# A change to a kernel

A Trainium2 kernel in raw Bass. Each change is traced through the code before it is run; then its result is given, and at the end why.

## The inputs

From the reference program:

~~~python
kernel_name = 'mk_decoder_preln_d1_seqx_r8_6c8fbd'
~~~

The reference program's inputs, by name, type and shape:

~~~text
x: float32 [2, 512, 128]
ctx_1024: float32 [2, 32, 128]
L0_attn_W_qkv: float32 [128, 384]
L0_attn_b_qkv: float32 [384]
L0_attn_W_out: float32 [128, 128]
L0_attn_b_out: float32 [128]
L0_attn_rel_emb_k: float32 [129, 8]
L0_attn_rel_emb_v: float32 [129, 8]
L0_xattn_conv_w: float32 [4, 128, 128]
L0_xattn_conv_b: float32 [128]
L0_ffn_Wq: float32 [128, 128]
L0_ffn_Wk_c: float32 [128, 32]
L0_ffn_Wv_c: float32 [128, 32]
L0_ffn_Wk: float32 [32, 128]
L0_ffn_Wv: float32 [32, 128]
L0_ffn_Wo: float32 [128, 128]
L0_ffn_W_shared_in: float32 [128, 512]
L0_ffn_W_shared_out: float32 [256, 128]
L0_ffn_W1_shared: float32 [128, 512]
L0_ffn_W2_experts: float32 [8, 256, 128]
L0_ffn_Wg_gate: float32 [128, 2]
L0_ffn_We_gate: float32 [128, 8]
L0_ffn_group_bias: float32 [2]
L0_ffn_expert_bias: float32 [8]
L0_ffn_norm1_w: float32 [128]
L0_ffn_norm2_w: float32 [128]
~~~

## The kernel

This version passes the check below. Parts that the changes do not touch are left out, as marked.

~~~python
from contextlib import ExitStack
import concourse.bass as bass
from concourse import mybir
F32 = mybir.dt.float32
BF16 = mybir.dt.bfloat16
ALU = mybir.AluOpType
ACT = mybir.ActivationFunctionType
AX_X = mybir.AxisListType.X
P = 128
B, S, D, H = 2, 512, 128, 16
HD = D // H
NT = B * S // P
IT = S // P
TOK = B * S
R = 64
SLOTS = 6
KR = HD * SLOTS
PR = 64 + KR
Q_PARTS = (0, 1, 2, 0, 0, 1)
K_PARTS = (0, 0, 0, 1, 2, 1)
EXT = 512
ZERO = 255
VW = HD + 1
DC, HID, NE, NG = 32, 256, 8, 2
EPG = NE // NG
LN_EPS, RMS_EPS = 1e-5, 1e-6
Q_SCALE = float(HD) ** -0.5
Q = 64
STEPS = S // Q
CH = 8
BB = 16
XB = (3, 7)
V_ACT = (0, 1, 2, 3)
V_DVE = tuple(q for q in range(4) if q not in V_ACT)
LEAD = 28
SILU_FIRST = 2
HID_FIRST = 3
FIRST_BIAS = 24
HI_AT = 0
M_LEAD = 4
CTX, RATE = 32, 4
CONV = CTX // RATE
C_BQ, C_BK, C_LO, C_HI = range(4)
R_BV, R_LO, R_HI, R_BOUT, R_CONV, R_N1, R_N2 = range(7)
def slots_of(s):
    it, half = divmod(s, 2)
    ja = min(max(it if half else it - 1, 0), IT - 2)
    rest = [j for j in range(IT) if j not in (ja, ja + 1)]
    return [(ja, 0), (ja + 1, 0)] + [(j, 1 if j < ja else 2) for j in rest]
def shared_bank_units():
    units, count = [], {}
    def add(n, kind, args, sem, k=1):
        count[sem] = count.get(sem, 0) + k
        units.append((n, kind, args, sem, count[sem]))
    of_tile = {it: [("s", (IT * b + it, p, e)) if r is None else ("r", (IT * b + it, r, e))
                    for b in range(B) for p, r in [(p, None) for p in range(H // 2)] + [(None, r) for r in range(3)]
                    for e in range(2)] for it in range(IT)}
    plan = [(-1, u) for u in of_tile[0]] + [(-1, ("m", (0,)))]
    for it in range(1, IT):
        first = 0 if it == 1 else 2 * CH * (it - 1) - M_LEAD
        last = 2 * CH * it - M_LEAD
        us = of_tile[it]
        plan += [(first + k * (last - first) // len(us), u) for k, u in enumerate(us)] + [(last, ("m", (it,)))]
    for s_ in range(STEPS):
        plan += [(CH * (s_ + 1) + 2 + 3 * u, ("v", (s_, u))) for u in range(2)]
    for n, (kind, args) in sorted(plan, key=lambda x: x[0]):
        add(n, kind, args, {"s": "m_done", "r": "r_done", "m": "mT_ready", "v": "crel_ready"}[kind], 4 if kind == "v" else 1)
    return units
def build(nc, t):
    with ExitStack() as ctx:
        def sb(name, shape, dt=F32):
            return ctx.enter_context(nc.sbuf_tensor(name, shape, dt))
# ... lines 73 to 75 left out
        q_op = sb("q_op", [P, 2, H // 2, TOK], BF16)
# ... lines 77 to 81 left out
        ctxT = sb("ctxT", [P, CH, S])
        p_out = sb("p_out", [P, 2, 4, P])
        crel = sb("crel", [HD, Q, B * H])
        ident = sb("ident", [P, P])
# ... lines 86 to 94 left out
        m_qk = sb("m_qk", [P, NT, H])
        m_rel = sb("m_rel", [P, NT, H])
        neg_m = sb("neg_m", [P, NT, H])
# ... lines 98 to 108 left out
        neg_mT = sb("neg_mT", [H, B * P], BF16)
# ... lines 110 to 113 left out
        w_so = wide[:, 1536:1792].rearrange("p (k o) -> p k o", k=2)
        w_2 = wide[:, 1792:3840].rearrange("p (k n) -> p k n", k=2)
# ... lines 116 to 123 left out
        hid = [arena[:, 2048 * n:2048 + 2048 * n].rearrange("p (k t) -> p k t", k=2) for n in range(2)]
# ... lines 125 to 136 left out
        gsc = arena[:, 8192:9216]
        ps = ctx.enter_context(nc.psum_tensor("ps", [P, 8, 512], F32))
        units = shared_bank_units()
        names = """x_psum ld_x ld_w ld_rel ld_one ln_var ln_std ln_out xT_psum xT_ready
        q_psum k_psum v_psum f_ready cols_ready rows_ready q_split k_split lo_split hi_split lo_ready hi_ready relv_ready v_ready vf_ready
        scr_q scr_k scr_lo scr_hi scr_rel op_q op_k op_lo op_hi rel_zero rel_ready rel_split
        s_psum m_done r_psum r_done negm_ready mT_psum mT_ready m_rows pv_zero
        bias_psum bias_ready st_psum z_ready zexp_done oexp_done pv_done vrel_psum crel_ready
        crel_added ctx_ready ctx_tr ctx_norm cn_psum cn_ready y_psum x_added xb_ready
        ld_wide ld_spare ld_ctx shift_in shift1 shift_done memT_psum memT_ready comp_psum comp_ready
        x2_ready sw_ready lat_psum lat_ready q2_psum k2_psum v2_psum v2_ready rot_done part_ready rope_psum latk_psum latv_psum latk_ready latv_ready
        t_psum t_done n_ready nT_psum nT_ready n_rows n_rows_odd out_ready g_psum g_exp g_pv g_ctx g_nfree
        sq_done rms_var rms_std rms_done gate_psum g_sub g_soft e_sub e_soft gate_done a_psum silu_done hid_ready y3_psum
        y3_done sq2_done dve pool out_done v_one""".split()
        sm = {n: ctx.enter_context(nc.semaphore(n)) for n in names}
        block = ctx.enter_context(nc.Block())
        def row_of(h, b):
            return H * (h % 2) + 2 * (h // 2) + b
        def units_of(n):
            return [(k, *u[1:]) for k, u in enumerate(units) if u[0] == n]
        @block.sync
        def _(sp):
            sp.dma_start(x[:, :, :], t["x"].rearrange("b (t p) d -> p (b t) d", p=P)).then_inc(sm["ld_x"], 16)
            sp.dma_start(ident[:, :], t["ident"]).then_inc(sm["ld_w"], 16)
            sp.dma_start(w_qkv[:, :], t["w_qkv"]).then_inc(sm["ld_w"], 16)
            sp.dma_start(cols[:, 0:4], t["cols"]).then_inc(sm["ld_w"], 16)
# ... lines 163 to 165 left out
            zeros = lambda r, n: bass.AP(t["zeros"].tensor, 0, [[0, r], [1, n]])
            sp.dma_start(k_op[PR:PR + 1, :, :, :].rearrange("o a b c -> o (a b c)"), t["ones"]).then_inc(sm["ld_one"], 16)
            sp.dma_start(k_op[KR:64, :, :, :].rearrange("o a b c -> o (a b c)"), zeros(64 - KR, 3 * (H // 2) * TOK)).then_inc(sm["ld_one"], 16)
            for e, (r0, r1) in enumerate(((KR, PR), (0, 64))):
                sp.dma_start(q_op[r0:r1, e, :, :].rearrange("o b c -> o (b c)"), zeros(r1 - r0, (H // 2) * TOK)).then_inc(sm["ld_one"], 16)
            sp.dma_start(rel_k[:, :], bass.AP(t["zeros"].tensor, 0, [[0, P], [1, EXT]])).then_inc(sm["rel_zero"], 16)
            def write_parts(n, parts, done, val, scr, cols_=slice(0, TOK)):
                sp.wait_ge(sm[done], val)
                sp.dma_start(t["scr"][n][:, :, cols_], parts[:, :, cols_]).then_inc(sm[scr], 16)
            def read_rows(n, dst, scr, val, op, c0=0, w=TOK):
                sp.wait_ge(sm[scr], val)
                for e in range(2):
                    src = bass.AP(t["scr"].tensor, n * P * SLOTS * TOK + e * KR * TOK + c0,
                                  [[TOK, KR], [2 * KR * TOK, H // 2], [1, w]])
                    sp.dma_start((dst[64 * e:64 * e + KR, e] if op == "op_q" else dst[64 * e:64 * e + KR])[:, :, c0:c0 + w], src).then_inc(sm[op], 16)
            wq = lambda b: write_parts(0, parts_q, "q_split", b + 1, "scr_q", slice(b * S, b * S + S))
            wk = lambda b: write_parts(1, parts_k, "k_split", b + 1, "scr_k", slice(b * S, b * S + S))
# ... lines 183 to 195 left out
            for u in range(2):
                sp.dma_start(rel_k[64 * u:64 * u + KR, :],
                             t["scr_rel"].rearrange("d s n -> (d s) n")).then_inc(sm["rel_ready"], 16)
            rk(1)
            write_parts(3, parts_hi, "hi_split", 1, "scr_hi")
            sp.dma_start(rel_v[:, :], bass.AP(t["relv_ext"].tensor, 0, [[HD, P], [1, 384 * HD]])
                         ).then_inc(sm["relv_ready"], 16)
            read_rows(3, k_op[:, 2], "scr_hi", 16, "op_hi")
            write_parts(2, parts_lo, "lo_split", 1, "scr_lo")
            read_rows(2, k_op[:, 1], "scr_lo", 16, "op_lo")
            for it in range(IT):
                sp.wait_ge(sm["mT_ready"], it + 1)
                for e in range(2):
                    dst = q_op[PR:PR + 1, e, :, :].rearrange("o p (b t) -> o p b t", b=B)[:, :, :, it * P:it * P + P]
                    sp.dma_start(dst, neg_mT[8 * e:8 * e + 8, :].rearrange("p (b t) -> p b t", b=B)).then_inc(sm["m_rows"], 16)
            sp.wait_ge(sm["st_psum"], 2 * STEPS * CH)
            sp.dma_start(w_conv, t["w_conv"].rearrange("r i o -> i r o")).then_inc(sm["ld_wide"], 16)
            sp.dma_start(w_in[0], t["w_sin"]).then_inc(sm["ld_wide"], 16)
            sp.dma_start(w_in[1], t["w_1"]).then_inc(sm["ld_wide"], 16)
            sp.dma_start(w_so, t["w_so"].rearrange("(k i) o -> i k o", i=P)).then_inc(sm["ld_wide"], 16)
            for k in range(2):
                sp.dma_start(w_2[:, k, :].rearrange("p (e o) -> p e o", e=NE),
                             t["w_2"].rearrange("e (k i) o -> k i e o", i=P)[k]).then_inc(sm["ld_wide"], 16)
            for dst, name in ((cos, "cos"), (sin, "sin"), (w_q, "w_q"), (w_o, "w_o"), (w_kc, "w_kc"), (w_vc, "w_vc"),
                              (w_k, "w_k"), (w_v, "w_v"), (w_gate[:, 0:NG], "w_gg"), (w_gate[:, NG:], "w_ge")):
                sp.dma_start(dst, t[name]).then_inc(sm["ld_spare"], 16)
            for dst, name, n in ((b_gate[:, 0:NG], "b_gg", NG), (b_gate[:, NG:], "b_ge", NE), (tri, "tri", 16)):
                sp.dma_start(dst, bass.AP(t[name].tensor, 0, [[0, P], [1, n]])).then_inc(sm["ld_spare"], 16)
            sp.wait_ge(sm["ctx_tr"], NT)
            sp.dma_start(shifted[P - CTX:P, 3:NT:4, :], t["ctx"].rearrange("b t d -> t b d")).then_inc(sm["shift_in"], 16)
# ... lines 226 to 232 left out
            for b in range(B):
                sp.dma_start(shifted[P - CONV:P, IT * b + 1, :], comp[CONV * b:CONV * b + CONV, :]).then_inc(sm["shift_in"], 16)
            for b in range(B):
                bs = slice(b * S, b * S + S)
# ... lines 237 to 240 left out
            for n in range(B * 4):
                b, g = divmod(n, 4)
                sp.wait_ge(sm["nT_ready"], n + 1)
                for e in range(2):
                    sp.dma_start(q_op[PR:PR + 1, e, 2 * g:2 * g + 2, b * S:b * S + S],
                                 nm_T[2 * e:2 * e + 2, n % 2, :]).then_inc(sm["n_rows" if n % 2 == 0 else "n_rows_odd"], 16)
            for tt in range(NT):
                b, it = divmod(tt, IT)
# ... lines 249 to 254 left out
            def link(ins):
                chain[0] += 1
                ins.then_inc(sm["pool"], 1)
                pool.wait_ge(sm["pool"], chain[0])
# ... lines 259 to 303 left out
        def _(act):
            def ln_sqrt(n):
                act.wait_ge(sm["ln_var"], n + 1)
                act.activation(std[:, :], var[:, :], ACT.Sqrt).then_inc(sm["ln_std"], 1)
            def copy_xT(n):
                for c in range(2):
                    act.wait_ge(sm["xT_psum"], NT * n + 4 * c + 4)
                    act.activation(xnT[:, 512 * c:512 * c + 512], ps[:, c, :], ACT.Identity).then_inc(sm["xT_ready"], 1)
            ln_sqrt(0)
            copy_xT(0)
            act.wait_ge(sm["cols_ready"], 1)
            def operand(n, o, src, bias, scale, cs, done):
                act.activation(f32_of[n][:, cs], src, ACT.Identity, bias=bias, scale=scale).then_inc(sm[done], 1)
                act.activation(o[:, 0, cs], src, ACT.Identity, bias=bias, scale=scale).then_inc(sm[done], 1)
            for b in range(B):
                cs = slice(b * S, b * S + S)
# ... lines 320 to 325 left out
            act.wait_ge(sm["v_psum"], 1)
            act.activation(v_f32, ps[:, 0:2, :].rearrange("p a b -> p (a b)"), ACT.Identity).then_inc(sm["vf_ready"], 1)
            operand(2, parts_lo, k_psum, cols[:, 5:6], 1.0, slice(0, TOK), "lo_ready")
            def bias_evac(s, k):
# ... lines 330 to 334 left out
                act.activation(band[:, s % 3, :, col:col + BB],
                               ps[:, 4, :].rearrange("p (i h) -> p h i", i=BB), ACT.Identity).then_inc(sm["bias_ready"], 1)
            last_v = {u[2][0]: k for k, u in enumerate(units) if u[1] == "v"}
            def copy_units(n):
                for k, kind, a, sem, val in units_of(n):
                    if kind == "m":
                        act.wait_ge(sm["x_psum"], k + 1)
                        if a[0] >= 1:
                            act.wait_ge(sm["m_rows"], 32 * a[0])
                        act.activation(neg_mT[:, :], ps[0:H, XB[k % 2], 0:B * P], ACT.Identity).then_inc(sm[sem], 1)
                    if kind == "v" and V_ACT:
                        act.wait_ge(sm["x_psum"], k + 1)
                        s, u = a
                        if s >= 1:
                            act.wait_ge(sm["crel_added"], s)
                        for q in V_ACT:
                            i0 = 16 * q + 8 * u
                            act.activation(crel[:, i0:i0 + 8, :].rearrange("d i h -> d (i h)"), ps[32 * q:32 * q + HD, XB[k % 2], 0:256],
                                           ACT.Identity).then_inc(sm[sem], 1)
            act.wait_ge(sm["hi_split"], 1)
            for k in range(CH):
                bias_evac(0, k)
            copy_units(-1)
            act.wait_ge(sm["scr_hi"], 16)
            act.wait_ge(sm["scr_lo"], 16)
            for n in range(STEPS * CH + 2 * CH):
                s, c = divmod(n, CH)
                g, b = divmod(c, 2)
                if s < STEPS:
                    act.wait_ge(sm["st_psum"], 2 * n + 2)
                    if n >= 2:
                        act.wait_ge(sm["pv_done"], n - 1)
                    act.activation(p_out[:, n % 2, :, :].rearrange("p (a e) c -> p e a c", e=2),
                                   ps[:, (2 * n + 1) % 3, :].rearrange("p (e a c) -> p e a c", e=2, a=2), ACT.Exp
# ... lines 369 to 376 left out
            def copy_ctxn(k, tt):
                act.wait_ge(sm["cn_psum"], NT * k + tt + 1)
                act.activation(xnT[:, tt * P:tt * P + P], ps[:, 2 + tt % 2, 0:P], ACT.Identity).then_inc(sm["cn_ready"], 1)
            def tile_sqrt(n, tt):
                act.wait_ge(sm["ln_var"], 1 + NT * n + tt + 1)
                act.activation(std[:, tt:tt + 1], var[:, tt:tt + 1], ACT.Sqrt).then_inc(sm["ln_std"], 1)
# ... lines 383 to 388 left out
            def rms_sqrt(k, tt):
                act.wait_ge(sm["rms_var"], NT * k + tt + 1)
                act.activation(std[:, tt:tt + 1], var[:, tt:tt + 1], ACT.Sqrt).then_inc(sm["rms_std"], 1)
# ... lines 392 to 401 left out
            def latent(kind, b):
                act.wait_ge(sm["latk_psum" if kind == 0 else "latv_psum"], b + 1)
                act.activation(latT[kind][:, b * S:b * S + S], ps[0:DC, (4, 1)[b], :], ACT.Identity
                               ).then_inc(sm["latk_ready" if kind == 0 else "latv_ready"], 1)
            def first_part(n, b):
                act.wait_ge(sm["rot_done"], 2 * b + n + 1)
                for slot in (0, 3, 4) if n == 0 else (0, 1, 2):
                    act.activation(parts2[n][:, slot, b * S:b * S + S], f32_of[n][:, b * S:b * S + S], ACT.Identity
                                   ).then_inc(sm["part_ready"], 1)
# ... lines 411 to 441 left out
            def silu_of(n):
                act.wait_ge(sm["a_psum"], n + 1)
                if n >= 4:
                    act.wait_ge(sm["hid_ready"], n - 3)
                act.activation(silu[:, n % 4, :], ps[:, 2 * (n % 3), :], ACT.Silu).then_inc(sm["silu_done"], 1)
# ... lines 447 to 463 left out
        def _(dve):
            chain = [0]
            def link(ins):
                chain[0] += 1
                ins.then_inc(sm["dve"], 1)
                dve.wait_ge(sm["dve"], chain[0])
# ... lines 470 to 508 left out
            def take_unit(k, kind, a, sem, val):
                bank = XB[k % 2]
                if kind == "s":
                    tt, p, e = a
                    dve.wait_ge(sm["x_psum"], k + 1)
                    dve.tensor_reduce(m_qk[:, tt, 8 * e + p:8 * e + p + 1], ps[:, bank, :], AX_X, ALU.max).then_inc(sm[sem], 1)
                if kind == "r":
                    tt, r, e = a
                    nh = min(3, H // 2 - 3 * r)
                    dve.wait_ge(sm["x_psum"], k + 1)
                    dve.tensor_reduce(m_rel[:, tt, 8 * e + 3 * r:8 * e + 3 * r + nh],
                                      ps[:, bank, 0:nh * (2 * R + 1)].rearrange("p (h c) -> p h c", h=nh),
                                      AX_X, ALU.max).then_inc(sm[sem], 1)
                if kind == "m":
                    it = a[0]
                    dve.wait_ge(sm["r_done"], 12 * (it + 1))
                    dve.wait_ge(sm["m_done"], 32 * (it + 1))
                    dve.scalar_tensor_tensor(neg_m[:, it:NT:IT, :], m_qk[:, it:NT:IT, :], -1.0, m_rel[:, it:NT:IT, :],
                                             ALU.mult, ALU.subtract).then_inc(sm["negm_ready"], 1)
                if kind == "v" and V_DVE:
                    dve.wait_ge(sm["x_psum"], k + 1)
                    s, u = a
                    if s >= 1:
                        dve.wait_ge(sm["crel_added"], s)
                    for q in V_DVE:
                        i0 = 16 * q + 8 * u
                        dve.tensor_copy(crel[:, i0:i0 + 8, :].rearrange("d i h -> d (i h)"), ps[32 * q:32 * q + HD, bank, 0:256]
                                        ).then_inc(sm[sem], 1)
            def ctx_evac(s):
                dve.wait_ge(sm["crel_added"], s + 1)
                if s == 0:
                    dve.wait_ge(sm["lo_split"], 1)
                dve.tensor_copy(ctxT[:, :, Q * s:Q * s + Q], ps[:, 5 + s % 2, :].rearrange("p (c i) -> p c i", i=Q)
                                ).then_inc(sm["ctx_ready"], 1)
            for u in units_of(-1):
                if u[0] == HI_AT:
                    dve.wait_ge(sm["hi_ready"], 2)
                    split_rest(f32_of[3], parts_hi, slot_of(K_PARTS), rest_dve, "hi_split")
                    dve.wait_ge(sm["lo_ready"], 2)
                    dve.memset(ps[:, 5:7, :], 0.0).then_inc(sm["pv_zero"], 1)
                take_unit(*u)
            for n in range(STEPS * CH + 2 * CH):
                s, c = divmod(n, CH)
                g, b = divmod(c, 2)
                if c == 1 and s >= 2:
                    ctx_evac(s - 2)
                us = units_of(n)
                if s < STEPS:
                    dve.wait_ge(sm["st_psum"], 2 * n + 1)
                    if c in (0, 4):
                        dve.wait_ge(sm["bias_ready"], CH * (s + 1))
                    z = band[:, s % 3, :, :].rearrange("p (e k b) c -> p e k b c", e=2, b=B)[:, :, 2 * g:2 * g + 2, b, :]
                    dve.tensor_tensor(z, ps[:, 2 * n % 3, :].rearrange("p (e a c) -> p e a c", e=2, a=2), z, ALU.add
# ... lines 562 to 564 left out
            def ln_stats(tt):
                link(dve.bn_stats(stats[:, tt, :], x[:, tt, :]))
                link(dve.bn_aggr(mv[:, tt, :], stats[:, tt, :]))
                dve.tensor_scalar(var[:, tt:tt + 1], mv[:, tt, 1:2], LN_EPS, None, ALU.add).then_inc(sm["ln_var"], 1)
            def ln_norm(n, tt):
                dve.wait_ge(sm["ln_std"], 1 + NT * n + tt + 1)
                link(dve.reciprocal(rstd[:, tt:tt + 1], std[:, tt:tt + 1]))
                dve.tensor_scalar(xn[:, tt, :], x[:, tt, :], mv[:, tt, 0:1], rstd[:, tt:tt + 1],
                                  ALU.subtract, ALU.mult).then_inc(sm["ln_out"], 1)
            def rms_var(k, tt):
                dve.wait_ge(sm["sq_done"], NT * k + tt + 1)
                dve.tensor_scalar(var[:, tt:tt + 1], mv[:, tt, k:k + 1], 1.0 / D, RMS_EPS, ALU.mult, ALU.add).then_inc(sm["rms_var"], 1)
            def rms_out(k, tt):
                dve.wait_ge(sm["rms_std"], NT * k + tt + 1)
                link(dve.reciprocal(rstd[:, tt:tt + 1], std[:, tt:tt + 1]))
                dst, gain, done = ((xn, R_N1, "ln_out"), (shifted, R_N2, "rms_done"))[k]
                dve.scalar_tensor_tensor(dst[:, tt, :], xn[:, tt, :], rstd[:, tt:tt + 1], rows[:, gain, :], ALU.mult, ALU.mult
                                         ).then_inc(sm[done], 1)
            def attn_finish(k, dst, resid, later):
                for tt in range(NT + max(later)):
                    if tt < NT:
                        dve.wait_ge(sm["ctx_tr"], NT * k + tt + 1)
                        src = ps[:, tt % 2, :].rearrange("p (h r) -> p h r", r=32)
                        link(dve.reciprocal(rsum[:, tt % 2, :], src[:, :, HD]))
                        rs = rsum[:, tt % 2, :]
                        dve.tensor_tensor(dst[:, tt, :].rearrange("p (h d) -> p h d", d=HD), src[:, :, 0:HD],
                                          bass.AP(rs.tensor, rs.offset, [[2 * H, P], [1, H], [0, HD]]), ALU.mult
                                          ).then_inc(sm["ctx_norm"], 1)
                    if tt == 0 and k == 0:
                        dve.wait_ge(sm["xb_ready"], 1)
                    if 3 <= tt < NT + 3:
                        dve.wait_ge(sm["y_psum"], NT * k + tt - 2)
                        dve.tensor_tensor(resid[:, tt - 3, :], ps[:, 4 + (tt - 3) % 2, 0:P], resid[:, tt - 3, :], ALU.add
                                          ).then_inc(sm["x_added"], 1)
                    for lag, step in sorted(later.items()):
                        if 0 <= tt - lag < NT:
                            step(tt - lag)
            def after_add(tt):
                dve.wait_ge(sm["x_added"], tt + 1)
                ln_stats(tt)
# ... lines 605 to 644 left out
            for j in range(-LEAD, 128 + 10):
                su = j + LEAD
                if su < 128:
# ... lines 648 to 653 left out
                    if k == 15:
                        dve.wait_ge(sm["t_done"], 16 * m + 16)
                        dve.tensor_scalar(neg_m[:, IT * b:IT * b + IT, 4 * g:4 * g + 4], m_qk[:, IT * b:IT * b + IT, 4 * g:4 * g + 4],
                                          -1.0, None, ALU.mult).then_inc(sm["n_ready"], 1)
                if j >= 21 and (j - 21) % 16 == 0:
                    n = (j - 21) // 16
                    b, g = divmod(n, 4)
                    dve.wait_ge(sm["g_pv"], 4 * n + 4)
                    dve.tensor_copy(ctxT[:, 2 * g + b, :], ps[:, 6, :]).then_inc(sm["g_ctx"], 1)
            attn_finish(1, ctxn, xn, {5: lambda u: rms_var(0, u), 6: lambda u: rms_out(0, u)})
            def cut(a, n, w=1):
                v = gsc[:, a:a + NT * n * w]
                return v.rearrange("p (t n) -> p t n", n=n) if w == 1 else v.rearrange("p (t n w) -> p t n w", n=n, w=w)
            def spread(v, n):
                return bass.AP(v.tensor, v.offset, [v.ap[0], v.ap[1], [0, n]])
            def hidden(n):
                c, w, k = n // 4, (n // 2) % 2, n % 2
                dve.wait_ge(sm["silu_done"], n + 1)
                dve.tensor_tensor(hid[w][:, k, c * 512:c * 512 + 512], ps[:, 2 * (n % 3) + 1, :], silu[:, n % 4, :], ALU.mult
                                  ).then_inc(sm["hid_ready"], 1)
            for n in range(SILU_FIRST):
                hidden(n)
# ... lines 676 to 715 left out
            dve.tensor_tensor(gate[:, :, 0:4], keep, spread(first, 4), ALU.mult)
            link(dve.tensor_tensor(gate[:, :, 4:8], keep, spread(second, 4), ALU.mult))
            for n in range(HID_FIRST, 8):
                hidden(n)
            def combine(tt):
                dve.wait_ge(sm["y3_psum"], tt + 1)
                b0 = 3 * (tt % 2)
                expert = lambda e: ps[:, b0 + e // 4, (e % 4) * D:(e % 4) * D + D]
                acc, acc2 = xn[:, tt, :], odd_sum[:, tt % 2, :]
                def link2(ins):
                    chain[0] += 1
                    ins.then_inc(sm["dve"], 1)
                    dve.wait_ge(sm["dve"], chain[0] - 1)
                link2(dve.tensor_tensor(acc, ps[:, b0 + 2, 0:D], acc, ALU.add))
                link2(dve.tensor_scalar(acc2, expert(1), gate[:, tt, 1:2], None, ALU.mult))
                for e in (0, 3, 2, 5, 4, 7):
                    a = acc2 if e % 2 else acc
                    link2(dve.scalar_tensor_tensor(a, expert(e), gate[:, tt, e:e + 1], a, ALU.mult, ALU.add))
                link(dve.scalar_tensor_tensor(acc, expert(6), gate[:, tt, 6:7], acc, ALU.mult, ALU.add))
                dve.tensor_tensor(acc, acc, acc2, ALU.add).then_inc(sm["y3_done"], 1)
            for tt in range(NT + 1):
                if tt < NT:
# ... lines 738 to 743 left out
        def _(pe):
            def transpose_x(n):
                for tt in range(NT):
                    pe.wait_ge(sm["ln_out"], NT * n + tt + 1)
                    pe.transpose(ps[:, tt // 4, (tt % 4) * P:(tt % 4) * P + P], xn[:, tt, :], ident[:, :]).then_inc(sm["xT_psum"], 1)
            pe.wait_ge(sm["ld_w"], 80)
            transpose_x(0)
# ... lines 751 to 759 left out
            def fill_unit(k, kind, a, sem, val):
                bank = XB[k % 2]
                if k >= 2:
                    pe.wait_ge(sm[units[k - 2][3]], units[k - 2][4])
                if kind == "s":
                    tt, p, e = a
                    b = tt // IT
                    i = pe.matmul(ps[:, bank, :], q_op[0:PR, e, p, tt * P:tt * P + P], k_op[0:PR, 0, p, b * S:b * S + S], start=True, stop=True)
                if kind == "r":
                    tt, r, e = a
                    for j, p in enumerate(range(3 * r, min(3 * r + 3, H // 2))):
                        i = pe.matmul(ps[:, bank, j * (2 * R + 1):(j + 1) * (2 * R + 1)],
                                      q_op[0:PR, e, p, tt * P:tt * P + P], rel_k[0:PR, ZERO - R:ZERO + R + 1], start=True, stop=True)
                if kind == "m":
                    pe.wait_ge(sm["negm_ready"], a[0] + 1)
                    for b in range(B):
                        i = pe.transpose(ps[0:H, bank, b * P:b * P + P], neg_m[:, IT * b + a[0], :], ident[:, :])
                if kind == "v":
                    s, u = a
                    if u == 0:
                        pe.wait_ge(sm["zexp_done"], CH * (s + 1))
                    for ii in range(8):
                        for slot in range(2):
                            jt = slots_of(s)[slot][0]
                            for q in range(4):
                                qi = 16 * q + 8 * u + ii
                                w = P * jt - (Q * s + qi) + ZERO
                                i = pe.matmul(ps[32 * q:32 * q + HD, bank, B * H * ii:B * H * (ii + 1)], rel_v[:, w * HD:(w + 1) * HD],
                                              band[:, s % 3, :, slot * Q + qi], start=(slot == 0), stop=(slot == 1), skip_group_check=True)
                i.then_inc(sm["x_psum"], 1)
            def bias_block(s, k):
                n, jt = CH * s + k, slots_of(s)[k // 4][0]
                if n >= 1:
                    pe.wait_ge(sm["bias_ready"], n)
                for ii in range(BB):
                    i = Q * s + BB * (k % 4) + ii
                    w = P * jt - i + ZERO
                    mm = pe.matmul(ps[:, 4, B * H * ii:B * H * (ii + 1)], rel_k[0:PR, w:w + P], q_flat[0:PR, :, i], start=True, stop=True)
                mm.then_inc(sm["bias_psum"], 1)
            def scores(m):
                n, other = divmod(m, 2)
                s, c = divmod(n, CH)
                g, b = divmod(c, 2)
                if m >= 3:
                    if other:
                        pe.wait_ge(sm["z_ready"], n)
                    else:
                        pe.wait_ge(sm["oexp_done"], n - 1)
                for k, (jt, v) in enumerate(slots_of(s)[2 * other:2 * other + 2]):
                    for e in range(2):
                        for a in range(2):
                            col = 2 * P * e + P * a + Q * k
                            i = pe.matmul(ps[:, m % 3, col:col + Q],
                                          k_op[0:PR + 1, v, 2 * g + a, b * S + jt * P:b * S + jt * P + P],
                                          q_op[0:PR + 1, e, 2 * g + a, b * S + Q * s:b * S + Q * s + Q],
                                          start=True, stop=True)
                i.then_inc(sm["st_psum"], 1)
            def products(n):
                s, c = divmod(n, CH)
                g, b = divmod(c, 2)
                pe.wait_ge(sm["oexp_done"], n + 1)
                pe.wait_ge(sm["zexp_done"], n + 1)
                if c == 0 and s >= 2:
                    pe.wait_ge(sm["ctx_ready"], s - 1)
                for slot, (jt, v) in enumerate(slots_of(s)):
                    for hh in range(4):
                        h = 4 * g + hh
                        if slot < 2:
                            rhs = band[:, s % 3, row_of(h, b), slot * Q:slot * Q + Q]
                        else:
                            rhs = p_out[:, n % 2, hh, (slot - 2) * Q:(slot - 1) * Q]
                        i = pe.matmul(ps[32 * hh:32 * hh + VW, 5 + s % 2, Q * c:Q * c + Q],
                                      v_sb[:, v, IT * b + jt, h * VW:h * VW + VW], rhs,
                                      start=(c == 0 and slot == 0), stop=False, skip_group_check=True)
                i.then_inc(sm["pv_done"], 1)
            def add_crel(s):
                pe.wait_ge(sm["crel_ready"], 8 * (s + 1))
                for c in range(CH):
                    g, b = divmod(c, 2)
                    for hh in range(4):
                        i = pe.matmul(ps[32 * hh:32 * hh + HD, 5 + s % 2, Q * c:Q * c + Q], ident[0:HD, 0:HD],
                                      crel[:, :, row_of(4 * g + hh, b)], start=False, stop=True, skip_group_check=True)
                i.then_inc(sm["crel_added"], 1)
            pe.wait_ge(sm["f_ready"], 8)
            pe.wait_ge(sm["ld_one"], 64)
            first = units_of(-1)
            for k, u in enumerate(first):
                if k == 0 or (u[1] == "s" and u[2][0] == IT and first[k - 1][2][0] == 0):
                    b = 1 if k else 0
                    pe.wait_ge(sm["op_q"], 32 * (b + 1))
                    pe.wait_ge(sm["op_k"], 32 * (b + 1))
                if u[1] == "r":
                    pe.wait_ge(sm["rel_ready"], 32)
                if k >= FIRST_BIAS and (k - FIRST_BIAS) % 2 == 0 and (k - FIRST_BIAS) // 2 < CH:
                    if k == FIRST_BIAS:
                        pe.wait_ge(sm["hi_ready"], 2)
                        pe.wait_ge(sm["lo_ready"], 2)
                    bias_block(0, (k - FIRST_BIAS) // 2)
                fill_unit(*u)
            for name, val in (("pv_zero", 1), ("m_rows", 32), ("ld_one", 64), ("v_ready", 3), ("op_hi", 32)):
                pe.wait_ge(sm[name], val)
            scores(0)
            scores(1)
            for n in range(STEPS * CH + 2 * CH):
                s, c = divmod(n, CH)
                us = units_of(n)
                nxt = n + 1 if n + 1 < STEPS * CH else None
                if nxt and nxt % (2 * CH) == 0:
                    pe.wait_ge(sm["m_rows"], 32 * (nxt // (2 * CH) + 1))
                if nxt == 3 * CH:
                    pe.wait_ge(sm["op_lo"], 32)
                if nxt == 1:
                    pe.wait_ge(sm["relv_ready"], 16)
                if nxt:
                    scores(2 * nxt)
# ... lines 875 to 890 left out
            def attn_finish(k, src, w):
                for tt in range(NT + 2):
                    b, it = divmod(tt, IT)
                    if tt < NT:
                        if tt >= 2:
                            pe.wait_ge(sm["ctx_norm"], NT * k + tt - 1)
                        for g in range(4):
                            i = pe.transpose(ps[:, tt % 2, g * P:g * P + P], ctxT[:, 2 * g + b, it * P:it * P + P], ident[:, :])
                        i.then_inc(sm["ctx_tr"], 1)
                    if 1 <= tt <= NT:
                        u = tt - 1
                        pe.wait_ge(sm["ctx_norm"], NT * k + u + 1)
                        if u >= 2:
                            pe.wait_ge(sm["cn_ready"], NT * k + u - 1)
                        pe.transpose(ps[:, 2 + u % 2, 0:P], src[:, u, :], ident[:, :]).then_inc(sm["cn_psum"], 1)
                    if tt >= 2:
                        u = tt - 2
                        pe.wait_ge(sm["cn_ready"], NT * k + u + 1)
                        if u >= 2:
                            pe.wait_ge(sm["x_added"], NT * k + u - 1)
                        pe.matmul(ps[:, 4 + u % 2, 0:P], xnT[:, u * P:u * P + P], w, start=True, stop=True).then_inc(sm["y_psum"], 1)
            pe.wait_ge(sm["ctx_ready"], STEPS)
            attn_finish(0, ctxn0, w_out[:, :])
            pe.wait_ge(sm["ln_out"], NT + IT + 3)
            for b in range(B):
                i = pe.transpose(ps[:, 0, CTX * b:CTX * b + CTX], xn[0:CTX, IT * b + 2, :], ident[0:CTX, 0:CTX])
# ... lines 917 to 922 left out
            for tt in range(NT):
                pe.wait_ge(sm["ln_out"], NT * 2 + tt + 1)
                pe.transpose(ps[:, tt // 4, (tt % 4) * P:(tt % 4) * P + P], xn[:, tt, :], ident[:, :]).then_inc(sm["xT_psum"], 1)
            def project(bank, w, rhs, b, done=None):
                i = pe.matmul(ps[0:w.shape[1], bank, :], w, rhs[:, b * S:b * S + S], start=True, stop=True)
                if done:
                    i.then_inc(sm[done], 1)
# ... lines 930 to 954 left out
            for j in range(-LEAD, 128 + 8):
# ... lines 956 to 989 left out
                if 0 <= k < 32 and half < 2:
# ... lines 991 to 1000 left out
                    if half:
                        i.then_inc(sm["g_pv"], 1)
            pe.wait_ge(sm["g_ctx"], 8)
            attn_finish(1, ctxn, w_o)
            def mlp(n):
                c, w, k = n // 4, (n // 2) % 2, n % 2
                if n >= 3:
                    pe.wait_ge(sm["hid_ready"], n - 2)
                for z in range(2):
                    i = pe.matmul(ps[:, 2 * (n % 3) + z, :], w_in[w][:, HID * z + P * k:HID * z + P * k + P], xnT[:, c * 512:c * 512 + 512],
                                  start=True, stop=True)
                i.then_inc(sm["a_psum"], 1)
            def transpose_again(tt):
                pe.wait_ge(sm["ln_out"], NT * 3 + tt + 1)
                pe.transpose(ps[:, 6 + tt // 4, (tt % 4) * P:(tt % 4) * P + P], xn[:, tt, :], ident[:, :]).then_inc(sm["xT_psum"], 1)
            def gate_logits(tt):
                i = pe.matmul(ps[:, 6, 10 * tt:10 * tt + 10], xnT[:, tt * P:tt * P + P], w_gate, start=True, stop=True)
                if tt == NT - 1:
                    i.then_inc(sm["gate_psum"], 1)
# ... lines 1020 to 1028 left out
            pe.wait_ge(sm["xT_ready"], 6)
            for tt in range(IT, NT):
                gate_logits(tt)
            for n in range(1, 8):
                mlp(n)
            for tt in range(NT):
                b0 = 3 * (tt % 2)
                if tt == 0:
                    pe.wait_ge(sm["hid_ready"], 8)
                if tt >= 2:
                    pe.wait_ge(sm["y3_done"], tt - 1)
                for c in range(2):
                    for k in range(2):
                        pe.matmul(ps[:, b0 + c, :], hid[1][:, k, tt * P:tt * P + P], w_2[:, k, c * 512:c * 512 + 512],
                                  start=(k == 0), stop=(k == 1))
                for k in range(2):
                    i = pe.matmul(ps[:, b0 + 2, 0:D], hid[0][:, k, tt * P:tt * P + P], w_so[:, k, :], start=(k == 0), stop=(k == 1))
                i.then_inc(sm["y3_psum"], 1)
def kernel(**inputs):
    import numpy as np
    import concourse.bacc as bacc
    from concourse.bass_utils import run_bass_kernel_spmd
    a = {k: np.ascontiguousarray(v) for k, v in inputs.items()}
    off = np.clip(np.arange(EXT) - ZERO, -R, R) + R
    relk, relv = a["L0_attn_rel_emb_k"], a["L0_attn_rel_emb_v"]
    bqkv = a["L0_attn_b_qkv"]
    import ml_dtypes
    freq = (np.float32(1.0) / np.float32(10000.0) ** (np.arange(0, HD, 2, dtype=np.float32) / np.float32(HD))).astype(np.float32)
    angle = np.tile(np.repeat(freq, 2), H)[:, None] * np.arange(S, dtype=np.float32)[None, :]
    arrays = {
        "x": a["x"],
        "w_qkv": a["L0_attn_W_qkv"],
        "w_out": a["L0_attn_W_out"],
        "ident": np.eye(P, dtype=np.float32),
        "zeros": np.zeros((1, 3 * (H // 2) * TOK), ml_dtypes.bfloat16),
        "ones": np.ones((1, 3 * (H // 2) * TOK), ml_dtypes.bfloat16),
        "cols": np.ascontiguousarray(np.stack([bqkv[:D], bqkv[D:2 * D], np.tile(relk[0], H), np.tile(relk[2 * R], H)], 1)),
        "rows": np.ascontiguousarray(np.stack([bqkv[2 * D:], np.tile(relv[0], H), np.tile(relv[2 * R], H), a["L0_attn_b_out"],
                          a["L0_xattn_conv_b"], a["L0_ffn_norm1_w"], a["L0_ffn_norm2_w"]])),
        "relk_ext": np.ascontiguousarray(relk[off].T),
        "relv_ext": relv[off],
        "ctx": a["ctx_1024"],
        "w_conv": a["L0_xattn_conv_w"],
        "w_q": a["L0_ffn_Wq"], "w_kc": a["L0_ffn_Wk_c"], "w_vc": a["L0_ffn_Wv_c"],
        "w_k": a["L0_ffn_Wk"], "w_v": a["L0_ffn_Wv"], "w_o": a["L0_ffn_Wo"],
        "w_sin": a["L0_ffn_W_shared_in"], "w_so": a["L0_ffn_W_shared_out"],
        "w_1": a["L0_ffn_W1_shared"], "w_2": a["L0_ffn_W2_experts"],
        "w_gg": a["L0_ffn_Wg_gate"], "w_ge": a["L0_ffn_We_gate"],
        "b_gg": a["L0_ffn_group_bias"], "b_ge": a["L0_ffn_expert_bias"],
        "cos": np.ascontiguousarray(np.cos(angle)), "sin": np.ascontiguousarray(np.sin(angle)),
        "tri": np.tril(np.ones((EPG, EPG), np.float32), -1).reshape(-1),
    }
    nc = bacc.Bacc("TRN2", target_bir_lowering=False, num_devices=1)
    t = {n: nc.dram_tensor("in_" + n, v.shape, mybir.dt.from_np(v.dtype), kind="ExternalInput").ap() for n, v in arrays.items()}
    t["scr"] = nc.dram_tensor("scr", (4, P, SLOTS, TOK), BF16, kind="Internal").ap()
    t["scr_rel"] = nc.dram_tensor("scr_rel", (HD, SLOTS, EXT), BF16, kind="Internal").ap()
    t["out"] = nc.dram_tensor("out", (B, S, D), F32, kind="ExternalOutput").ap()
    build(nc, t)
    r = run_bass_kernel_spmd(nc, [{"in_" + n: v for n, v in arrays.items()}], core_ids=[0])
    return r.results[0]["out"]
~~~

## The check

Each version is built for the chip and then run in the instruction-level simulator with its race detector on. The run must end, and the outputs must be finite and agree with the reference within bounds. A version can fail by a data race, a semaphore race, a deadlock, NaN or inf, wrong values, a read of memory that it has not written, or a refusal by the build. The simulator fills memory that was never written with NaN and refuses most reads of bytes that still belong to an earlier tile. The race detector takes semaphore waits and drains, with what follows from them, as order. Queue order serves between TensorE's matmuls and transposes, except in the row-tile case below; on another engine it does not order a compute instruction's write after an earlier compute instruction's read, whatever the distance. It also counts as data races, when nothing orders them, two engines on one PSUM bank and 32-partition quadrant, reads included; two matmuls from different row tiles of one tiling mode into one bank and quadrant; and two Pool instructions in which different Q7 cores both read or both write the same 16 partitions, the cores being counted from each operand's start partition. A wait on an engine's compute instruction covers its earlier compute instructions. Most reads of SBUF or PSUM bytes last written under another tensor's name are refused, padding included.

## Change 1, to the kernel above

~~~diff
--- before.py
+++ after.py
@@ -29,15 +29,17 @@
 STEPS = S // Q
 CH = 8
 BB = 16
+Y_BANKS = ((4, 5, 6), (0, 1, 7))
 XB = (3, 7)
 V_ACT = (0, 1, 2, 3)
 V_DVE = tuple(q for q in range(4) if q not in V_ACT)
 LEAD = 28
-SILU_FIRST = 2
+SILU_FIRST = 1
 HID_FIRST = 3
-FIRST_BIAS = 24
+FIRST_BIAS = 6
 HI_AT = 0
-M_LEAD = 4
+M_EARLY, M_RATE = 8, 5
+M_FIRST, M_LEAD, M_END = 3, 1, 2
 CTX, RATE = 32, 4
 CONV = CTX // RATE
 C_BQ, C_BK, C_LO, C_HI = range(4)
@@ -52,15 +54,22 @@
     def add(n, kind, args, sem, k=1):
         count[sem] = count.get(sem, 0) + k
         units.append((n, kind, args, sem, count[sem]))
-    of_tile = {it: [("s", (IT * b + it, p, e)) if r is None else ("r", (IT * b + it, r, e))
-                    for b in range(B) for p, r in [(p, None) for p in range(H // 2)] + [(None, r) for r in range(3)]
-                    for e in range(2)] for it in range(IT)}
-    plan = [(-1, u) for u in of_tile[0]] + [(-1, ("m", (0,)))]
-    for it in range(1, IT):
-        first = 0 if it == 1 else 2 * CH * (it - 1) - M_LEAD
-        last = 2 * CH * it - M_LEAD
-        us = of_tile[it]
-        plan += [(first + k * (last - first) // len(us), u) for k, u in enumerate(us)] + [(last, ("m", (it,)))]
+    plan, n_m = [], {}
+    for it in range(IT):
+        us = [(kind, (IT * b + it, *a)) for b in range(B)
+              for kind, a in [("s", (p, e)) for p in range(H // 2) for e in range(2)] + [("r", (r, e)) for r in range(3) for e in range(2)]]
+        half = len(us) // 2
+        for k, u in enumerate(us):
+            if it == 0:
+                n = -1 if k < half + M_EARLY else (k - half - M_EARLY) // M_RATE
+            else:
+                first = 2 * CH * (it - 1) - M_LEAD if it > 1 else M_FIRST
+                n = first + k * (2 * CH * it - 1 - M_END - first) // len(us)
+            plan.append((n, u))
+            if k == half - 1:
+                plan.append((n if it == 0 else n + 1, ("m", (it, 0))))
+            if k == len(us) - 1:
+                plan.append((n if it == 0 else n + 1, ("m", (it, 1))))
     for s_ in range(STEPS):
         plan += [(CH * (s_ + 1) + 2 + 3 * u, ("v", (s_, u))) for u in range(2)]
     for n, (kind, args) in sorted(plan, key=lambda x: x[0]):
@@ -140,7 +149,7 @@
         names = """x_psum ld_x ld_w ld_rel ld_one ln_var ln_std ln_out xT_psum xT_ready
         q_psum k_psum v_psum f_ready cols_ready rows_ready q_split k_split lo_split hi_split lo_ready hi_ready relv_ready v_ready vf_ready
         scr_q scr_k scr_lo scr_hi scr_rel op_q op_k op_lo op_hi rel_zero rel_ready rel_split
-        s_psum m_done r_psum r_done negm_ready mT_psum mT_ready m_rows pv_zero
+        s_psum m_done r_psum r_done negm_ready mT_psum mT_ready m_rows0 m_rows1 pv_zero
         bias_psum bias_ready st_psum z_ready zexp_done oexp_done pv_done vrel_psum crel_ready
         crel_added ctx_ready ctx_tr ctx_norm cn_psum cn_ready y_psum x_added xb_ready
         ld_wide ld_spare ld_ctx shift_in shift1 shift_done memT_psum memT_ready comp_psum comp_ready
@@ -152,6 +161,7 @@
         block = ctx.enter_context(nc.Block())
         def row_of(h, b):
             return H * (h % 2) + 2 * (h // 2) + b
+        m_rows = ("m_rows0", "m_rows1")
         def units_of(n):
             return [(k, *u[1:]) for k, u in enumerate(units) if u[0] == n]
         @block.sync
@@ -204,10 +214,11 @@
             write_parts(2, parts_lo, "lo_split", 1, "scr_lo")
             read_rows(2, k_op[:, 1], "scr_lo", 16, "op_lo")
             for it in range(IT):
-                sp.wait_ge(sm["mT_ready"], it + 1)
-                for e in range(2):
-                    dst = q_op[PR:PR + 1, e, :, :].rearrange("o p (b t) -> o p b t", b=B)[:, :, :, it * P:it * P + P]
-                    sp.dma_start(dst, neg_mT[8 * e:8 * e + 8, :].rearrange("p (b t) -> p b t", b=B)).then_inc(sm["m_rows"], 16)
+                for b in range(B):
+                    sp.wait_ge(sm["mT_ready"], B * it + b + 1)
+                    for e in range(2):
+                        sp.dma_start(q_op[PR:PR + 1, e, :, b * S + it * P:b * S + it * P + P],
+                                     neg_mT[8 * e:8 * e + 8, b * P:b * P + P]).then_inc(sm[m_rows[b]], 16)
             sp.wait_ge(sm["st_psum"], 2 * STEPS * CH)
             sp.dma_start(w_conv, t["w_conv"].rearrange("r i o -> i r o")).then_inc(sm["ld_wide"], 16)
             sp.dma_start(w_in[0], t["w_sin"]).then_inc(sm["ld_wide"], 16)
@@ -339,9 +350,10 @@
                 for k, kind, a, sem, val in units_of(n):
                     if kind == "m":
                         act.wait_ge(sm["x_psum"], k + 1)
-                        if a[0] >= 1:
-                            act.wait_ge(sm["m_rows"], 32 * a[0])
-                        act.activation(neg_mT[:, :], ps[0:H, XB[k % 2], 0:B * P], ACT.Identity).then_inc(sm[sem], 1)
+                        it, b = a
+                        if it >= 1:
+                            act.wait_ge(sm[m_rows[b]], 32 * it)
+                        act.activation(neg_mT[:, b * P:b * P + P], ps[0:H, XB[k % 2], 0:P], ACT.Identity).then_inc(sm[sem], 1)
                     if kind == "v" and V_ACT:
                         act.wait_ge(sm["x_psum"], k + 1)
                         s, u = a
@@ -359,7 +371,7 @@
             act.wait_ge(sm["scr_lo"], 16)
             for n in range(STEPS * CH + 2 * CH):
                 s, c = divmod(n, CH)
-                g, b = divmod(c, 2)
+                b, g = divmod(c, CH // B)
                 if s < STEPS:
                     act.wait_ge(sm["st_psum"], 2 * n + 2)
                     if n >= 2:
@@ -520,10 +532,11 @@
                                       ps[:, bank, 0:nh * (2 * R + 1)].rearrange("p (h c) -> p h c", h=nh),
                                       AX_X, ALU.max).then_inc(sm[sem], 1)
                 if kind == "m":
-                    it = a[0]
-                    dve.wait_ge(sm["r_done"], 12 * (it + 1))
-                    dve.wait_ge(sm["m_done"], 32 * (it + 1))
-                    dve.scalar_tensor_tensor(neg_m[:, it:NT:IT, :], m_qk[:, it:NT:IT, :], -1.0, m_rel[:, it:NT:IT, :],
+                    it, b = a
+                    tt = IT * b + it
+                    dve.wait_ge(sm["r_done"], 6 * (B * it + b + 1))
+                    dve.wait_ge(sm["m_done"], 16 * (B * it + b + 1))
+                    dve.scalar_tensor_tensor(neg_m[:, tt, :], m_qk[:, tt, :], -1.0, m_rel[:, tt, :],
                                              ALU.mult, ALU.subtract).then_inc(sm["negm_ready"], 1)
                 if kind == "v" and V_DVE:
                     dve.wait_ge(sm["x_psum"], k + 1)
@@ -549,7 +562,7 @@
                 take_unit(*u)
             for n in range(STEPS * CH + 2 * CH):
                 s, c = divmod(n, CH)
-                g, b = divmod(c, 2)
+                b, g = divmod(c, CH // B)
                 if c == 1 and s >= 2:
                     ctx_evac(s - 2)
                 us = units_of(n)
@@ -659,7 +672,7 @@
                     n = (j - 21) // 16
                     b, g = divmod(n, 4)
                     dve.wait_ge(sm["g_pv"], 4 * n + 4)
-                    dve.tensor_copy(ctxT[:, 2 * g + b, :], ps[:, 6, :]).then_inc(sm["g_ctx"], 1)
+                    dve.tensor_copy(ctxT[:, 4 * b + g, :], ps[:, 6, :]).then_inc(sm["g_ctx"], 1)
             attn_finish(1, ctxn, xn, {5: lambda u: rms_var(0, u), 6: lambda u: rms_out(0, u)})
             def cut(a, n, w=1):
                 v = gsc[:, a:a + NT * n * w]
@@ -719,14 +732,14 @@
                 hidden(n)
             def combine(tt):
                 dve.wait_ge(sm["y3_psum"], tt + 1)
-                b0 = 3 * (tt % 2)
-                expert = lambda e: ps[:, b0 + e // 4, (e % 4) * D:(e % 4) * D + D]
+                banks = Y_BANKS[tt % 2]
+                expert = lambda e: ps[:, banks[e // 4], (e % 4) * D:(e % 4) * D + D]
                 acc, acc2 = xn[:, tt, :], odd_sum[:, tt % 2, :]
                 def link2(ins):
                     chain[0] += 1
                     ins.then_inc(sm["dve"], 1)
                     dve.wait_ge(sm["dve"], chain[0] - 1)
-                link2(dve.tensor_tensor(acc, ps[:, b0 + 2, 0:D], acc, ALU.add))
+                link2(dve.tensor_tensor(acc, ps[:, banks[2], 0:D], acc, ALU.add))
                 link2(dve.tensor_scalar(acc2, expert(1), gate[:, tt, 1:2], None, ALU.mult))
                 for e in (0, 3, 2, 5, 4, 7):
                     a = acc2 if e % 2 else acc
@@ -771,9 +784,9 @@
                         i = pe.matmul(ps[:, bank, j * (2 * R + 1):(j + 1) * (2 * R + 1)],
                                       q_op[0:PR, e, p, tt * P:tt * P + P], rel_k[0:PR, ZERO - R:ZERO + R + 1], start=True, stop=True)
                 if kind == "m":
-                    pe.wait_ge(sm["negm_ready"], a[0] + 1)
-                    for b in range(B):
-                        i = pe.transpose(ps[0:H, bank, b * P:b * P + P], neg_m[:, IT * b + a[0], :], ident[:, :])
+                    it, b = a
+                    pe.wait_ge(sm["negm_ready"], B * it + b + 1)
+                    i = pe.transpose(ps[0:H, bank, 0:P], neg_m[:, IT * b + it, :], ident[:, :])
                 if kind == "v":
                     s, u = a
                     if u == 0:
@@ -799,7 +812,7 @@
             def scores(m):
                 n, other = divmod(m, 2)
                 s, c = divmod(n, CH)
-                g, b = divmod(c, 2)
+                b, g = divmod(c, CH // B)
                 if m >= 3:
                     if other:
                         pe.wait_ge(sm["z_ready"], n)
@@ -816,7 +829,7 @@
                 i.then_inc(sm["st_psum"], 1)
             def products(n):
                 s, c = divmod(n, CH)
-                g, b = divmod(c, 2)
+                b, g = divmod(c, CH // B)
                 pe.wait_ge(sm["oexp_done"], n + 1)
                 pe.wait_ge(sm["zexp_done"], n + 1)
                 if c == 0 and s >= 2:
@@ -835,7 +848,7 @@
             def add_crel(s):
                 pe.wait_ge(sm["crel_ready"], 8 * (s + 1))
                 for c in range(CH):
-                    g, b = divmod(c, 2)
+                    b, g = divmod(c, CH // B)
                     for hh in range(4):
                         i = pe.matmul(ps[32 * hh:32 * hh + HD, 5 + s % 2, Q * c:Q * c + Q], ident[0:HD, 0:HD],
                                       crel[:, :, row_of(4 * g + hh, b)], start=False, stop=True, skip_group_check=True)
@@ -844,8 +857,8 @@
             pe.wait_ge(sm["ld_one"], 64)
             first = units_of(-1)
             for k, u in enumerate(first):
-                if k == 0 or (u[1] == "s" and u[2][0] == IT and first[k - 1][2][0] == 0):
-                    b = 1 if k else 0
+                if u[1] == "s" and u[2][1:] == (0, 0):
+                    b = u[2][0] // IT
                     pe.wait_ge(sm["op_q"], 32 * (b + 1))
                     pe.wait_ge(sm["op_k"], 32 * (b + 1))
                 if u[1] == "r":
@@ -856,7 +869,7 @@
                         pe.wait_ge(sm["lo_ready"], 2)
                     bias_block(0, (k - FIRST_BIAS) // 2)
                 fill_unit(*u)
-            for name, val in (("pv_zero", 1), ("m_rows", 32), ("ld_one", 64), ("v_ready", 3), ("op_hi", 32)):
+            for name, val in (("pv_zero", 1), ("m_rows0", 32), ("ld_one", 64), ("v_ready", 3), ("op_hi", 32)):
                 pe.wait_ge(sm[name], val)
             scores(0)
             scores(1)
@@ -864,8 +877,8 @@
                 s, c = divmod(n, CH)
                 us = units_of(n)
                 nxt = n + 1 if n + 1 < STEPS * CH else None
-                if nxt and nxt % (2 * CH) == 0:
-                    pe.wait_ge(sm["m_rows"], 32 * (nxt // (2 * CH) + 1))
+                if nxt and nxt % (2 * CH) in (0, CH // B):
+                    pe.wait_ge(sm[m_rows[nxt % CH // (CH // B)]], 32 * (nxt // (2 * CH) + 1))
                 if nxt == 3 * CH:
                     pe.wait_ge(sm["op_lo"], 32)
                 if nxt == 1:
@@ -895,7 +908,7 @@
                         if tt >= 2:
                             pe.wait_ge(sm["ctx_norm"], NT * k + tt - 1)
                         for g in range(4):
-                            i = pe.transpose(ps[:, tt % 2, g * P:g * P + P], ctxT[:, 2 * g + b, it * P:it * P + P], ident[:, :])
+                            i = pe.transpose(ps[:, tt % 2, g * P:g * P + P], ctxT[:, 4 * b + g, it * P:it * P + P], ident[:, :])
                         i.then_inc(sm["ctx_tr"], 1)
                     if 1 <= tt <= NT:
                         u = tt - 1
@@ -1032,17 +1045,19 @@
             for n in range(1, 8):
                 mlp(n)
             for tt in range(NT):
-                b0 = 3 * (tt % 2)
-                if tt == 0:
+                b0, b1, b2 = Y_BANKS[tt % 2]
+                if tt in (0, 1):
+                    pe.wait_ge(sm["hid_ready"], 6 + tt)
+                if tt == IT:
                     pe.wait_ge(sm["hid_ready"], 8)
                 if tt >= 2:
                     pe.wait_ge(sm["y3_done"], tt - 1)
                 for c in range(2):
                     for k in range(2):
-                        pe.matmul(ps[:, b0 + c, :], hid[1][:, k, tt * P:tt * P + P], w_2[:, k, c * 512:c * 512 + 512],
+                        pe.matmul(ps[:, (b0, b1)[c], :], hid[1][:, k, tt * P:tt * P + P], w_2[:, k, c * 512:c * 512 + 512],
                                   start=(k == 0), stop=(k == 1))
                 for k in range(2):
-                    i = pe.matmul(ps[:, b0 + 2, 0:D], hid[0][:, k, tt * P:tt * P + P], w_so[:, k, :], start=(k == 0), stop=(k == 1))
+                    i = pe.matmul(ps[:, b2, 0:D], hid[0][:, k, tt * P:tt * P + P], w_so[:, k, :], start=(k == 0), stop=(k == 1))
                 i.then_inc(sm["y3_psum"], 1)
 def kernel(**inputs):
     import numpy as np
~~~

### Trace

1. The diff, in order.
- Constants: `Y_BANKS` is new, `SILU_FIRST` goes from 2 to 1, `FIRST_BIAS` from 24 to 6, and the M_ pacing constants are replaced.
- `shared_bank_units`: "m" units split per (it, b), and part of tile 0 moves into the main loop.
- Semaphores: `m_rows` becomes `m_rows0` and `m_rows1`. SP writes q_op row PR per b, and ACT fills half of neg_mT.
- `divmod(c, CH // B)` in the ACT, DVE, scores, products and add_crel loops: b becomes the outer index of a step.
- DVE "m": neg_m per tile, waits of 6 and 16 per half.
- ctxT index `4 * b + g` in the copy and in attn_finish.
- combine and the last PE loop: banks (4,5,6) and (0,1,7), with waits on hid_ready.
- PE "m": one transpose. Prologue: the op_q/op_k wait is keyed on units (tt, 0, 0); `m_rows0` is waited before scores(0).
- Main loop: m_rows wait when nxt % 16 is 0 or 4.

2. Unit plan. Each b has 16 "s" and 6 "r" units, so len(us) = 44 and half = 22. For it=0, n = -1 for k < 30, then (k-30)//5: k=30..34 give 0, 35..39 give 1, 40..43 give 2. m(0,0) follows k=21 and m(0,1) follows k=43 at n=2. units_of(-1) therefore holds 31 units: indices 0..21 are b=0, 22 is m(0,0), 23..30 are the first eight "s" of b=1. Do all eight bias blocks fit? k = 6, 8, ..., 20 are eight values, all below 31. They fit, so bias_ready reaches 8 and that wait is not starved.

3. Later tiles. it=1: first = 3, span = 16-1-2-3 = 10. k=21 gives 7, so m(1,0) is at 8; k=43 gives 12, so m(1,1) is at 13. k=22 gives n=8 too, but the stable sort puts m(1,0) ahead of it. it=2 begins at 15. Could DVE wait on a later unit? m(1,0) needs r_done 6*3 = 18 and m_done 16*3 = 48; tile 0 gives 12 and 32, plus 6 and 16. Equal, so it closes. m(0,1) asks 12 and 32, also equal.

4. m_rows. SP waits mT_ready 2*it+b+1, matching add()'s order m(0,0), m(0,1), m(1,0). Each b takes two DMAs of 16, so 32 per it on its own semaphore. ACT waits 32*it on the same b before rewriting neg_mT's half. PE: nxt=4 gives index 4%8//4 = 1, value 32; m(0,1) is taken at n=2, before the wait in iteration 3. nxt=16 waits m_rows0 64, nxt=20 waits m_rows1 64. nxt=12 gives 12, no wait, and s=1 is still in tile 0. These close.

5. Step order. c = 4*b + g in the scores, products, add_crel and exponent loops. ctx_evac copies column block c into ctxT[:, c], and attn_finish reads 4*b+g. The later g_ctx copy writes 4*b+g as well. Consistent.

6. Final banks. mlp(5) uses banks 4,5; mlp(6) uses 0,1; mlp(7) uses 2,3. tt=0 writes 4,5,6 after hid_ready 6, which means hidden(5) has read 4,5. tt=1 writes 0,1,7 after hid_ready 7. Bank 7 was evacuated before xT_ready 6. Bank 6's gate logits are read by DVE before hidden(3..) in its order; some of those lines are left out. tt=0..3 need the first token half, hidden 0..3, and tt=4 waits 8. For tt>=2, y3_done covers the bank readers. This closes on the printed lines.

7. Prologue bias blocks. Which waits precede `bias_block(0, 0)` at k=6? `bias_block` issues
`pe.matmul(ps[:, 4, ...], rel_k[0:PR, w:w + P], q_flat[0:PR, :, i], ...)`
with an output of B*H = 32 columns per i, so the moving operand holds both batches, agreeing with `row_of(h, b)`. It thus reads q_op at token i and at token 512+i. The definition of q_flat is left out, but the 32-column width fixes both batches.

8. Waits on PE up to k=6: f_ready 8, ld_one 64, then at k=0 `op_q` >= 32*(0+1) and `op_k` >= 32, then hi_ready 2 and lo_ready 2. The b=1 wait, `op_q` >= 64, now fires at unit (4, 0, 0), index 23. The `rel_ready` >= 32 wait fires at the first "r", index 16. Formerly bias began at k=24, behind the rel_ready wait at 16 and the b=1 wait at 22. So six through twenty now run ahead of op_q 64, and k = 6..14 run ahead of rel_ready as well.

9. Does another chain cover them? rel_k is written by
`sp.dma_start(rel_k[64 * u:64 * u + KR, :], ...).then_inc(sm["rel_ready"], 16)`,
a DMA. Its only printed reader-side wait is PE's. hi_ready and lo_ready come from ACT activations; the printed lo operand waits only v_psum before it. lines 320 to 325 are left out, yet the operands there come from PSUM and have no need of the returned row DMAs. fill_unit waits come from DVE's reductions of earlier units, and DVE's hi_split work waits hi_ready and lo_ready. ACT's bias_evac follows hi_split; even so it cannot order block 0, which has no bias_ready wait. SP's issue order is no help: the Trainium skill's DMA page states that completion is not FIFO per issuing engine and only the full semaphore count means the data landed, and op_q at 32 does not cover the second batch's two DMAs.

10. Result of steps 8 and 9: matmul reads of rel_k[0:48] and [64:112], and of q_op rows 0..KR and 64.. at tokens 512 onward, are unordered with the DMA writes. If the reads come early, rel_k still holds zeros and the q_op rows for b=1 may be unwritten; if late, the unordered pair is still a race to the detector.

11. Deadlock there? PE at k=8 waits bias_ready 1; ACT needs hi_split; DVE does that at unit 0 before taking it, and needs only hi_ready and lo_ready. No cycle appears.

12. Weighing. The unit plan, row semaphores, index order and final banks close. The early bias blocks lack both waits on every schedule, so a data race on rel_k and q_op is expected to be met first; an unwritten q_op read or wrong values is the lesser alternative, depending on DMA timing.

Verdict before the run: it fails with a data race (chance of passing: 7 in 100).

### Result

The version read memory that it had not written, or went out of bounds.

~~~text
RuntimeError: Attempt to read data for sbuf tensor q_op (id: 9) accessed memory that's partially uninitialized
~~~

## Trying a fix

Steps 7 to 10 found it: `FIRST_BIAS = 6` lets `bias_block` read both batches of `q_op`, the tensor named, after only `op_q` 32. It needs `op_q` 64 and, for `rel_k`, `rel_ready` 32 before the first block.

~~~diff
--- before.py
+++ after.py
@@ -866,4 +866,6 @@
                 if k >= FIRST_BIAS and (k - FIRST_BIAS) % 2 == 0 and (k - FIRST_BIAS) // 2 < CH:
                     if k == FIRST_BIAS:
+                        pe.wait_ge(sm["op_q"], 64)
+                        pe.wait_ge(sm["rel_ready"], 32)
                         pe.wait_ge(sm["hi_ready"], 2)
                         pe.wait_ge(sm["lo_ready"], 2)
~~~

Four row DMAs give `op_q` 64 and two give `rel_ready` 32, so both operands have landed before block 0, and PE order covers the rest. All blocks stay ahead of unit 22, which ACT copies after its eight evacuations. The new risk is a deadlock, if a left-out split needs a unit from 6 on; that is unlikely. A second fault in the reordered steps or final banks could still show. Chance of passing: 87 in 100.

The patched version passed the check.

The pass confirms that the message is gone, no deadlock arises and no later fault shows in this check; the version was not run on a chip. It does not prove the `rel_ready` wait, which no run tested alone. The definition of `q_flat` is left out; that `bias_block` reads both batches of `q_op` through it is inferred from its 32 columns per token and agrees with the message and the pass. The patch cures the fault and keeps `FIRST_BIAS = 6`. Batch 0 units from index 6 now also stand behind both waits. The waits at indices 16 and, for `op_q`, 23 become redundant but harmless.

## Why change 1 failed

The deciding rule is in the Trainium skill's DMA page: data has landed only once the full semaphore count has arrived. For an operand that spans both batches, that count is 64.

Before the change, `FIRST_BIAS = 24` stood behind the batch 1 wait at index 22 and the `rel_ready` wait at 16. A chip could be harmed too: no printed wait holds the matmul back, so it can use stale rows (not run).

The trace in hindsight. Steps 7 to 10 reached the real cause; step 12 chose the wrong kind of failure. It called "an unwritten q_op read" the "lesser alternative", assuming that the detector's race report would come before the simulator's read check. Yet step 10 had already noted that the batch 1 rows "may be unwritten", and the bytes that the batch 1 row DMAs write have no earlier writer in the printed lines: the printed zero fills touch `q_op` only in rows `(KR, PR)` for e = 0 and `(0, 64)` for e = 1. Such a first read by a matmul, ahead of the first write, is refused at the read. The scratch round trip through `write_parts` and `read_rows`, and the tensor queue's counts of `32 * (b + 1)`, which put batch 0 first, pointed to late data, though the exact timing was not printed.

Step 12 treated both buffers alike, though step 10 had told them apart. `rel_k` has a zero fill by DMA (`rel_zero`), so an early read there would more likely show as a race or wrong values. That second gap, k = 6 to 14 ahead of `rel_ready`, was real in the failing version and is absent from the patched version.

To carry over. When a constant moves work earlier on a queue, list each wait it used to stand behind and every batch its operand spans. If a missing wait guards the first write of those bytes, weigh an unwritten read above a race report; a zero-filled buffer is a different case.
